# A change to a kernel

A Trainium2 kernel in raw Bass. Each change is traced through the code before it is run; then its result is given, and at the end why.

## The inputs

From the reference program:

~~~python
kernel_name = 'mk_recurrent_d2_jaxref_r8_bc4d9f'
~~~

The reference program's inputs, by name, type and shape:

~~~text
L0_attn_x: float32 [16, 256, 128]
L0_attn_gamma: float32 [128]
L0_attn_w_q: float32 [128, 1024]
L0_attn_w_kv: float32 [128, 2048]
L0_attn_null_kv: float32 [16, 4, 64]
L0_attn_q_scale: float32 [64]
L0_attn_k_scale: float32 [64]
L0_attn_w_out: float32 [1024, 128]
L0_ffn_gate_W: float32 [128, 8]
L0_ffn_gate_b: float32 [8]
L0_ffn_W1: float32 [8, 128, 512]
L0_ffn_b1: float32 [8, 512]
L0_ffn_W2: float32 [8, 512, 128]
L0_ffn_b2: float32 [8, 128]
L1_attn_Wq: float32 [128, 128]
L1_attn_Wk: float32 [128, 128]
L1_attn_Wv: float32 [128, 128]
L1_attn_Wfc: float32 [128, 128]
L1_attn_bfc: float32 [128]
L1_attn_gamma: float32 [128]
L1_attn_beta: float32 [128]
L1_ffn_Wg: float32 [128, 8]
L1_ffn_W1: float32 [8, 128, 512]
L1_ffn_b1: float32 [8, 512]
L1_ffn_W2: float32 [8, 512, 128]
L1_ffn_b2: float32 [8, 128]
~~~

## The kernel

This version passes the check below. Parts that the changes do not touch are left out, as marked.

~~~python
import concourse.bass as bass
from concourse import mybir
from contextlib import ExitStack
F32, I32 = mybir.dt.float32, mybir.dt.int32
ACT, ALU, AX = mybir.ActivationFunctionType, mybir.AluOpType, mybir.AxisListType
NB, N, D = 16, 256, 128
P = 128
T = NB * N
NT = T // P
H, DH = 16, 64
HC = H // 2
NNULL = 2
E, DFF = 8, 512
FC = DFF // P
BLK = 256
# ... lines 16 to 27 left out
ROW = D + 1
# ... lines 29 to 34 left out
NPAIR = H // 2
NU, NQ = 12, 8
# ... lines 37 to 45 left out
def ring_uses(g, part, more):
    return [u for u in RING_USES[g][part] if u[2] <= more]
def step_uses(b, g, part):
    more = min(2, NB - 1 - b) if isinstance(b, int) else 2
    extra = {(1, 1): "xt", (3, 1): "lg"}.get((g, part)) if isinstance(b, int) and b >= FB + 3 else None
# ... lines 51 to 58 stand in the diff
for _b in range(NB):
    for _u in step_order(_b):
        RING_AT[_b, _u] = RING_START + len(RING_AT)
RING_ALL = RING_START + len(RING_AT)
UNITS = [(0, 0), (0, 1), (0, 2), (0, 3), (1, 0), (1, 1), (1, 2), (1, 3), (0, 4), (0, 5), (1, 4), (1, 5)]
def block_kernel(nc, a):
# ... lines 65 to 70 left out
    with ctx:
# ... lines 72 to 75 left out
        bank = [ctx.enter_context(nc.psum_tensor(f"bank{i}", [P, 512], F32)) for i in range(8)]
        RING, SBANK, TBANK, MISC, OB = bank[0:2], bank[2:4], bank[4:6], bank[6], bank[7]
        const = sb("const", [P, C_END])
        ident, tri = const[:, C_ID:C_ID + P], const[:, C_TRI:C_TRI + P]
        nbias = const[:, C_NB:C_NB + 64]
        mask1 = const[:, C_M1:C_M1 + 256]
        ones = sb("ones", [P, P])
        fill = sb("fill", [P, FILL])
        pidx = sb("pidx", [P, 1])
        XN = sb("XN", [P, NT, ROW])
        RA = sb("RA", [P, NT * D])
        RS_ = sb("RS_", [P, NT, D])
        small = sb("small", [P, 640])
        qscale, gamma0, gamma1, beta1 = (small[:, i:i + 1] for i in range(4))
        kscale = small[:, 4:5]
        gateb = small[:, 8:16]
        wn = small[:, 16:48]
        bfc = small[:, 48:176]
        MV = small[:, 176:240].rearrange("p (n s) -> p n s", s=2)
        VE, RSTD, T1, T2 = (small[:, 240 + 32 * i:272 + 32 * i] for i in range(4))
        G1W, G2W = small[:, 368:400], small[:, 400:432]
        ST6 = small[:, 432:624].rearrange("p (n s) -> p n s", s=6)
        gw1, gw0 = small[:, 624:632], small[:, 632:640]
# ... lines 99 to 101 left out
        arena = sb("arena", [P, ARENA])
# ... lines 103 to 111 left out
        kT = take(2 * HC * N).rearrange("p (i c n) -> p i c n", i=2, c=HC)
        alibi = take(H * N).rearrange("p (h n) -> p h n", h=H)
        wqkv = take(3 * H * DH)
        Vt = take(2 * 2 * H * DH).rearrange("p (i t n) -> p i t n", i=2, t=2)
        OT0 = take(NPAIR * N).rearrange("p (c n) -> p c n", c=NPAIR)
        OT1 = take(NPAIR * N).rearrange("p (c n) -> p c n", c=NPAIR)
        OT = (OT0, OT1)
        wo0 = take(HC * D).rearrange("p (c n) -> p c n", c=HC)
        nvT = take(HC * 2 * H).rearrange("p (c n) -> p c n", c=HC)
        nvw = take(D, 2 * H)
        SPb = take(2 * 768).rearrange("p (i n) -> p i n", i=2)
        PTb = take(2 * 768).rearrange("p (i n) -> p i n", i=2)
        rB = take(NPAIR * N).rearrange("p (c n) -> p c n", c=NPAIR)
        xa = take(2 * N).rearrange("p (i n) -> p i n", i=2)
# ... lines 126 to 129 left out
        nkT = take(2 * H)
# ... lines 131 to 139 left out
        cT = take(N, 48)
# ... lines 141 to 147 stand in the diff
        at[0] = 0
# ... lines 149 to 171 left out
        GA = arena[:, 4096 + 1024 + 1600:4096 + 1024 + 1600 + 2 * NT * D].rearrange("p (k t n) -> p k t n", k=2, t=NT)
# ... lines 173 to 181 left out
        FFN0 = ffn_buffers(XNf[:, 0:SIZES[0]], spare[:, 0:SIZES[1]], spare[:, SIZES[1]:SIZES[1] + SIZES[2]],
                           RSf[:, 1536:1536 + SIZES[3]], RSf[:, 1536 + SIZES[3]:1536 + SIZES[3] + SIZES[4]],
                           RA[:, 0:SIZES[5]], RA[:, SIZES[5]:SIZES[5] + SIZES[6]])
        at[0] = 4096 + 1024 + 1600 + 2 * NT * D
# ... lines 186 to 194 stand in the diff
            "sn_full", "s_full", "scores_seen", "ttr_done", "sn_step", "exp_done", "nsub_done", "pn_done", "den_step", "pt_full",
            "pt_evac", "comb_ready", "comb_seen", "sp_seen", "comb_full", "comb_evac", "recip_out", "recip_in", "o_full", "o_evac", "o_scaled",
            "y_full", "y_evac",
            *[f"rows_in{q}" for q in range(NBUF)], *[f"w_in{q}" for q in range(NBUF)], "xT_full", "xT_evac", "h_full", "gelu_done",
# ... lines 199 to 202 left out
        class Chain:
            def __init__(self, eng, s):
                self.eng, self.s, self.n = eng, s, 0
            def __call__(self, ins):
                ins.then_inc(self.s, 1)
# ... lines 208 to 223 left out
        def rsqrt(eng, link, out, x, t1, t2, seed=True, rounds=3):
# ... lines 225 to 249 left out
        def norm_twice(v, link, src, i0, n):
            for i in range(i0, i0 + n):
                ins = v.bn_stats(ST6[:, i], src[:, i])
            link(ins)
            for i in range(i0, i0 + n):
                ins = v.bn_aggr(MV[:, i], ST6[:, i])
            link(ins)
            s = slice(i0, i0 + n)
            v.tensor_scalar(VE2[:, 0, s], MV[:, s, 1], EPS, None, ALU.add)
            link(v.tensor_scalar(VE2[:, 1, s], MV[:, s, 1], 1.0 + EPS, EPS * EPS, ALU.mult, ALU.add))
            rsqrt(v, link, RSTD2[:, :, s], VE2[:, :, s], T3[:, :, s], T4[:, :, s])
            v.scalar_tensor_tensor(out=NMR2[:, :, s], in0=MV[:, s, 0].unsqueeze(1).to_broadcast([P, 2, n]), scalar=-1.0,
                                   in1=RSTD2[:, :, s], op0=ALU.mult, op1=ALU.mult).then_inc(S["stats_ready"], 1)
        def first_norm(act, i0, n, stats):
            act.wait_ge(S["stats_ready"], stats)
            for i in range(i0, i0 + n):
                act.activation(XN[:, i, 0:D], RS_[:, i], ACT.Identity, bias=NMR2[:, 0, i:i + 1], scale=RSTD2[:, 0, i:i + 1])\
                   .then_inc(S["xn_ready"], 1)
        def second_norm(v, i0, n, stats):
            v.wait_ge(S["stats_ready"], stats)
            for i in range(i0, i0 + n):
                v.tensor_scalar(XN2[:, i], RS_[:, i], MV[:, i, 0:1], RSTD2[:, 1, i:i + 1], ALU.subtract, ALU.mult)\
                 .then_inc(S["xn2_ready"], 1)
# ... lines 273 to 277 left out
        te = lambda x: x.rearrange("p (t e) -> p t e", e=E)
        et = lambda x: x.rearrange("p (e t) -> p e t", e=E)
        cc = lambda lo, n: const[:, lo:lo + n]
        def masks(v, link, mem, M1):
            LG, EQ, TOT, INC, MX, KM, PZ, CNT, CMP = mem
            w8 = cc(C_W8, E).unsqueeze(1).to_broadcast([P, NT, E])
            up = lambda x: x.unsqueeze(2).to_broadcast([P, NT, E])
            link(v.tensor_reduce(MX, te(LG), AX.X, ALU.max))
            link(v.tensor_tensor(te(EQ), te(LG), up(MX), ALU.is_equal))
            link(v.tensor_tensor(te(EQ), te(EQ), w8, ALU.mult))
            link(v.tensor_reduce(KM, te(EQ), AX.X, ALU.max))
            v.tensor_tensor(te(M1), te(EQ), up(KM), ALU.is_equal).then_inc(S["mask_ready"], 1)
        def totals(v, mem, keep, before, total):
            TOT = mem[2]
            v.wait_ge(S["rank_full"], 1)
            v.tensor_copy(keep, before[:, 0:256])
            v.tensor_copy(et(TOT), te(total[:, 0:256]).rearrange("p t e -> p e t")).then_inc(S["rank_evac"], 1)
            v.wait_ge(S["rank_evac"], 1)
# ... lines 296 to 326 left out
            v.tensor_copy(slots[:, 0, :], KM).then_inc(S["slots_ready"], 1)
# ... lines 328 to 355 left out
            v.tensor_copy(RUN, ranked[:, 2 * E * n:2 * E * (n + 1)]).then_inc(S["rank_evac"], 1)
            link(v.tensor_reduce(VAL[:, t0:t0 + n].rearrange("p t k -> p (t k)"), te(EQ2[:, 0:2 * E * n]), AX.X, ALU.add))
            v.tensor_copy(slots[:, 0, t0:t0 + n], VAL[:, t0:t0 + n, 0])
            v.tensor_scalar(slots[:, 1, t0:t0 + n], VAL[:, t0:t0 + n, 1], -1.0, None, ALU.mult).then_inc(S["slots_ready"], 1)
# ... lines 360 to 416 left out
        def ffn_sync(sp, layer, nblk, base, scattered, first_rows=None):
# ... lines 418 to 427 left out
            def step(j, q):
                sp.wait_ge(S["xT_evac"], j + (base + 1))
                load_rows(j + NBUF, q)
                sp.wait_ge(S["ye_evac"], j + (base + 1))
                load_weights(j + NBUF, q)
# ... lines 433 to 467 left out
        def ffn_tensor(pe, layer, nblk, base, counts):
            XT, HB, YB = bank[0:2], bank[2:6], bank[6:8]
# ... lines 470 to 492 left out
            def step(j, q, i, more=2):
                if more >= 2:
                    turn(j + 2, (q + 2) % NBUF, i + (q + 2) // NBUF)
                if more >= 1:
                    up(j + 1, (q + 1) % NBUF, i + (q + 1) // NBUF)
                down(j, q)
# ... lines 499 to 507 left out
        def ffn_scalar(act, layer, nblk, base, counts):
            HB = bank[2:6]
# ... lines 510 to 535 left out
        def ffn_vector(v, layer, nblk, base, counts):
            XT, YB = bank[0:2], bank[6:8]
# ... lines 538 to 544 left out
            def add_b2(j, q, i):
                v.wait_ge(S["ye_full"], j + (base + 1))
                v.wait_ge(S[f"w_in{q}"], (i + (counts[q] + 1)) * 32)
                v.tensor_tensor(yb[:, q, :].rearrange("p (t d) -> p t d", t=2),
                                YB[q % 2][:, 0:2 * D].rearrange("p (t d) -> p t d", t=2),
                                b2b[:, q].unsqueeze(1).to_broadcast([P, 2, D]), ALU.add).then_inc(S["ye_evac"], 1)
# ... lines 551 to 554 left out
            def step(j, q, i, more=True):
                if not layer and not (isinstance(j, int) and j == 0):
                    silu2(j - 1, (q + NBUF - 1) % NBUF)
                if more:
                    evac_x(j + 2, (q + 2) % NBUF, i + (q + 2) // NBUF)
                add_b2(j, q, i)
# ... lines 561 to 566 left out
            for j in range(m, nblk):
                step(j, j % NBUF, j // NBUF, more=j + 2 < nblk)
            if not layer:
                silu2(nblk - 1, (nblk - 1) % NBUF)
# ... lines 571 to 580 stand in the diff
        first_tile = lambda m: 2 * SETS[m][0]
        set_tiles = lambda m: slice(2 * SETS[m][0], 2 * SETS[m][-1] + 2)
# ... lines 583 to 587 left out
        def _(sp):
            def load_x(h):
                s = slice(*XPART[h:h + 2])
                sp.dma_start(RS_[:, s], x_v[:, s]).then_inc(S[f"x_in{h}"], 16)
# ... lines 592 to 599 stand in the diff
                sp.dma_start(kscale[64 * h:64 * h + 64], a["L0_attn_k_scale"].unsqueeze(1)).then_inc(S["scales_in"], 16)
# ... lines 601 to 610 stand in the diff
            sp.dma_start(xe[1][NOROWS:NOROWS + BLK, :].rearrange("(p r) d -> p (r d)", p=P), fill[:, :]).then_inc(S["filled"], 16)
            def fill_part(i):
# ... lines 613 to 615 left out
                sp.dma_start(flat[i * n:i * n + 16 * k].rearrange("(p r) d -> p r d", p=16),
                             fill[0:16, :].unsqueeze(1).to_broadcast([16, k, FILL])).then_inc(S["filled"], 16)
            def load_xa(b, p):
                sp.dma_start(xa[:, p], RA[:, RB(b)]).then_inc(S[f"xa_in{p}"], 16)
            def next_xa(b, p):
                sp.wait_ge(S["sn_full"], b + 2)
                sp.wait_ge(S["ring_full"], ring_use(b, ("unit", NU - 1, 1)) + 1)
                load_xa(b + 3, 1 - p)
            def spread(b):
# ... lines 625 to 627 left out
                sp.dma_start(rdd, cT[2 * H:3 * H, :]).then_inc(S["recip_out"], 16)
# ... lines 629 to 685 left out
        def _(pool):
# ... lines 687 to 691 left out
            pool.memset(c15, 1.5).then_inc(S["c15_ready"], 1)
            pool.wait_ge(S["c15_ready"], 2)
            def squares(a_, use, slots=range(NQ)):
                for i in slots:
                    t, k = UNITS[i]
                    pool.wait_ge(S["ring_evac"], use(i) + 1)
                    if i >= 2:
                        pool.wait_ge(S["ss_done"], a_ * NQ + (i - 1))
                    r = raw[:, t, 512 * k:512 * k + 512]
                    pool.tensor_tensor(sq[:, i % 2], r, r, ALU.mult).then_inc(S["sq_done"], 1)
            def normalise(a_):
# ... lines 703 to 708 left out
                        pool.tensor_tensor(out, i0, i1, op).then_inc(S["newton"], 1)
                        n += 1
                        pool.wait_ge(S["newton"], a_ * 12 + n)
                for t in range(2):
                    for k in range(4):
                        pool.tensor_tensor(raw[:, t, 512 * k:512 * k + 512].rearrange("p (h d) -> p h d", d=DH),
# ... lines 715 to 720 stand in the diff
            def scale_out(b, p):
# ... lines 722 to 726 left out
            def residual0(m, k):
                t = set_tiles(m)
                if k == 0:
                    pool.wait_ge(S[f"x1_in{m % 2}"], (m // 2 + 1) * 32)
                    pool.wait_ge(S["y_evac"], 2 * SETS[m][-1] + 2)
                    ins = pool.tensor_tensor(RS_[:, t], RS_[:, t], XN[:, t, 0:D], ALU.mult)
                else:
                    pool.wait_ge(S["gated"], 2 * m + 1)
                    ins = pool.tensor_tensor(xr[:, t], xr[:, t], RS_[:, t], ALU.add)
                ins.then_inc(S["gated"], 1)
            def norm_root(m):
# ... lines 738 to 740 left out
                pool.tensor_scalar(T1[:, s], MV[:, s, 0], -1.0, None, ALU.mult).then_inc(S["root_step"], 1)
# ... lines 742 to 758 left out
            def step(b, tiles=(), normalised=False, group=None, choice=0):
                p = b % 2
                tiles = list(tiles)
                if b + 1 < NB and not normalised:
                    normalise(b + 1)
                if b + 2 < NB:
                    squares(b + 2, lambda i: ring_use(b, ("unit", i, 2)), range(2))
                if b > FB + 1:
                    norm_root(b - FB - 2)
                if b:
                    scale_out(b - 1, 1 - p)
                for i in range(2, NQ):
                    if b + 2 < NB:
                        squares(b + 2, lambda i: ring_use(b, ("unit", i, 2)), (i,))
                    if group is not None:
                        send_rows(group, choice, *((i - 2, i - 1) if i < 6 else (2 * i - 8, 2 * i - 6)))
                    n = 1 + (i > 5)
                    scatter_rows(pool, 0, 0, tiles[:n], "scattered")
                    tiles = tiles[n:]
                    if b > FB and i >= 6:
                        residual0(b - FB - 1, i - 6)
# ... lines 780 to 785 stand in the diff
            normalise(FB + 2)
# ... lines 787 to 804 left out
            def product(q):
                sl = slice(4 * q, 4 * q + 4)
                pool.wait_ge(S["silu_done"], q + 1)
                pool.tensor_tensor(RS_[:, sl], RS_[:, sl], GA[:, 0, sl], ALU.mult).then_inc(S["mixed_in"], 1)
            pool.wait_ge(S["attn1_done"], NT // 4)
            for q in range(8):
# ... lines 811 to 843 stand in the diff
                M = M12[:, t0:t0 + n].rearrange("p t k e -> p (t k e)")
                pe.wait_ge(S["mask_ready"], 2 + g)
                pe.wait_ge(S["rank_evac"], 1 + g)
                pe.matmul(out[:, 0:w].rearrange("p (t e) -> p t e", e=2 * E), ident, RUN.unsqueeze(1).to_broadcast([P, n + 1, 2 * E]),
# ... lines 848 to 851 left out
                mm.then_inc(S["rank_full"], 1)
            def turn1(m, out):
                t0, n = first_tile(m), 2 * len(SETS[m])
                pe.wait_ge(S["xn_ready"], NT + t0 + n)
# ... lines 856 to 858 left out
            def logits1(m, out):
                t0, n = first_tile(m), 2 * len(SETS[m])
                pe.wait_ge(S["gate1_in"], 16)
                for i in range(n):
# ... lines 863 to 872 stand in the diff
                    pe.wait_ge(S["ring_evac"], n - 1)
                if use[0] == "unit":
                    t, k = UNITS[use[1]]
                    mm = pe.matmul(RING[bnk][:, :], xa[:, p, t * P:(t + 1) * P], wqkv[:, 512 * k:512 * k + 512],
# ... lines 877 to 879 left out
                elif use[0] == "lg":
                    pe.wait_ge(S["ring_evac"], ring_use(b, ("xt", use[1], 0)) + 1)
                    mm = logits1(use[1], RING[bnk])
                else:
                    t, k = use[1] // 4, use[1] % 4
                    pe.wait_ge(S["qn_done"], b * NQ + (use[1] + 1 + NQ))
# ... lines 886 to 942 left out
            def step(b, p, i, more=2, before=True, flushed=False):
                g = RANK_STEP.get(b) if isinstance(b, int) else None
                def ring(c, part):
                    for use in step_uses(b, c, part):
                        if use == ("unit", 0, 2):
                            pe.wait_ge(S[f"xa_in{p}"], (i + 1) * 16)
                        ring_in(use, ring_bank(b, use), b, (p + use[2]) % 2)
                for c in range(NPAIR):
                    if c + 1 < NPAIR:
                        pe.wait_ge(S["ttr_done"], b * 16 + (2 * c + 2))
                        scores(p, c + 1)
                    elif more:
                        pe.wait_ge(S["ttr_done"], b * 16 + 16)
                        pe.wait_ge(S["ring_evac"], ring_use(b, ("qk", NQ - 1, 1)) + 1)
                        scores(1 - p, 0)
                    if c:
                        weigh(b, p, c - 1)
                    elif before and not flushed:
                        weigh(b - 1, 1 - p, NPAIR - 1)
                    ring(c, 0)
                    turn_p(b, c)
                    if c == 0 and before and not flushed:
                        turn_comb(b - 1)
                    if c == 3 and more:
                        if before:
# ... lines 968 to 1017 stand in the diff
            step(1, 1, 0)
            with pe.Fori(0, (FB - 1) // 2) as i:
                step(i * 2 + 2, 0, i + 1)
                step(i * 2 + 3, 1, i + 1)
# ... lines 1022 to 1024 left out
            pe.wait_ge(S["ring_evac"], ring_use(FB, ("unit", NU - 1, 1)) + 1)
# ... lines 1026 to 1028 left out
            for b in range(FB + 1, NB):
                step(b, b % 2, b // 2, more=min(2, NB - 1 - b), flushed=b == FB + 1)
            finish(NB - 1, 1)
            QK, OB1, SC, VB, RT, PT = bank[0:2], bank[2], bank[3], bank[4], bank[5], bank[7]
# ... lines 1033 to 1039 stand in the diff
                if b:
                    pe.wait_ge(S["v1_evac"], b)
# ... lines 1042 to 1081 left out
                                   start=True, stop=True)
                mm.then_inc(S["fc_full"], 1)
# ... lines 1084 to 1090 stand in the diff
            pe.wait_ge(S["pt_evac"], 16 * NB)
            pe.wait_ge(S["comb_evac"], NB)
# ... lines 1093 to 1116 left out
            pe.wait_ge(S["rank_evac"], 5)
# ... lines 1118 to 1123 left out
            pe.wait_ge(S["rank_evac"], 6)
# ... lines 1125 to 1135 left out
            ffn_tensor(pe, 1, NBLK1, NBLK0, loads1)
# ... lines 1137 to 1153 stand in the diff
            def logits1(m, src):
                t0, n = first_tile(m), 2 * len(SETS[m])
                return act.activation(LG[:, E * t0:E * (t0 + n)], src[:, 0:E * n], ACT.Copy)
            def ring_out(use, n_use, bnk, p):
# ... lines 1158 to 1160 left out
                if kind == "unit":
                    t, k = UNITS[n]
                    dst = raw[:, t, 512 * k:512 * k + 512] if k < 4 else Vt[:, p, t, 512 * (k - 4):512 * (k - 3)]
                    ins = act.activation(dst, src[:, :], ACT.Copy)
                elif kind in ("xt", "lg"):
                    ins = (tokens1 if kind == "xt" else logits1)(n, src)
                else:
                    t, k = n // 4, n % 4
                    s4 = src[:, :].rearrange("p (c n) -> p c n", c=4)
                    if k < 2:
                        ins = act.activation(qT[:, p, 4 * k:4 * k + 4, t * P:(t + 1) * P], s4, ACT.Copy, scale=qscale)
                    else:
                        ins = act.activation(kT[:, p, 4 * (k - 2):4 * (k - 2) + 4, t * P:(t + 1) * P], s4, ACT.Copy)
                ins.then_inc(S["ring_evac"], 1)
            def probs(b, p, c, k):
                act.wait_ge(S["ttr_done"], b * 16 + (2 * c + k + 1))
                h = 2 * c + k
                for t in range(2):
                    w = SPb[:, c % 2, 384 * k + P * t:384 * k + P * t + P * (t + 1)]
                    ins = act.activation(w, w, ACT.Exp, bias=nm[:, p, 16 * t + h:16 * t + h + 1], scale=-1.0,
                                         accum_out=den[:, p, 16 * t + h:16 * t + h + 1])
                ins.then_inc(S["exp_done"], 1)
# ... lines 1183 to 1185 left out
            def out_evac(b, p, i):
                act.wait_ge(S["o_full"], b * 4 + (i + 1))
                act.activation(OT[p][:, 2 * i:2 * i + 2], OB[:, :].rearrange("p (c n) -> p c n", c=2), ACT.Copy)\
# ... lines 1189 to 1195 stand in the diff
                for c in range(NPAIR):
                    if c == 0 and before:
                        out_evac(b - 1, 1 - p, 3)
                    elif c and c % 2 == 0:
                        out_evac(b, p, c // 2 - 1)
                    if c + 1 < NPAIR:
                        probs(b, p, c + 1, 0)
                    elif more:
                        probs(b + 1, 1 - p, 0, 0)
                    ring(c, 0)
                    if c + 1 < NPAIR:
                        probs(b, p, c + 1, 1)
                    elif more:
                        probs(b + 1, 1 - p, 0, 1)
                    if c == NPAIR - 1:
                        null_probs(b)
# ... lines 1212 to 1236 stand in the diff
            ffn_scalar(act, 0, NBLK0, 0, loads0)
            for b in range(FB + 1, NB):
# ... lines 1239 to 1248 stand in the diff
                act.wait_ge(S["qkv1_full"], b + 1)
                if b >= 2:
                    act.wait_ge(S["s1_full"], b - 1)
                act.activation(qk1[:, p], bank[p][:, :], ACT.Copy).then_inc(S["qk1_evac"], 1)
                if b >= 4:
                    act.wait_ge(S["o1_done"], b - 3)
                act.activation(v1[:, b % 4], bank[4][:, 0:N], ACT.Copy).then_inc(S["v1_evac"], 1)
# ... lines 1256 to 1322 left out
        def _(v):
            link = Chain(v, S["dve_step"])
            def sums(a_, i):
                t, k = UNITS[i]
                v.wait_ge(S["sq_done"], a_ * NQ + (i + 1))
                v.tensor_reduce(ss[:, t, 8 * k:8 * k + 8], sq[:, i % 2].rearrange("p (h d) -> p h d", d=DH),
                                AX.X, ALU.add).then_inc(S["ss_done"], 1)
            def seeds(a_):
                x, y, half = (m[:, :, :].rearrange("p t n -> p (t n)") for m in (ss, rn, xh))
                v.wait_ge(S["ss_done"], (a_ + 1) * NQ)
                v.tensor_scalar(x, x, 1e-24, None, ALU.max).then_inc(S["seed_step"], 1)
                v.wait_ge(S["seed_step"], a_ * 2 + 1)
                v.tensor_scalar(half, x, -0.5, None, ALU.mult)
                v.tensor_scalar(y.bitcast(I32), x.bitcast(I32), 1, None, ALU.logical_shift_right)\
                 .then_inc(S["seed_step"], 1)
# ... lines 1338 to 1374 stand in the diff
            def token_ids():
# ... lines 1376 to 1381 stand in the diff
                for t in range(2):
                    ins = v.tensor_tensor(snr[:, 32 * t:32 * t + 32].rearrange("p (h n) -> p h n", n=2),
                                          MISC[:, 32 * t:32 * t + 32].rearrange("p (h n) -> p h n", n=2),
                                          rn[:, t, 0:H].unsqueeze(2).to_broadcast([P, H, 2]), ALU.mult)
                ins.then_inc(S["sn_step"], 1)
# ... lines 1387 to 1392 left out
            def rows_max(b, p, c):
                v.wait_ge(S["s_full"], b * NPAIR + (c + 1))
                v.sem_inc(S["scores_seen"], 1)
                for k in range(2):
                    h = 2 * c + k
                    for t in range(2):
                        n = P * (t + 1)
                        ins = v.tensor_tensor_reduce(out=SPb[:, c % 2, 384 * k + P * t:384 * k + P * t + n],
# ... lines 1401 to 1403 left out
                    ins.then_inc(S["ttr_done"], 1)
            def turned(b, c):
# ... lines 1406 to 1412 left out
            def denominators(b, p):
# ... lines 1414 to 1419 left out
                v.reciprocal(comb[:, :, 2 * H:3 * H], dsum.rearrange("p (t h) -> p t h", t=2)).then_inc(S["rd1_done"], 1)
                v.wait_ge(S["rd1_done"], b + 1)
                for t in range(2):
                    ins = v.tensor_tensor(comb[:, t, 0:2 * H].rearrange("p (h n) -> p h n", n=2),
                                          pn[:, 32 * t:32 * t + 32].rearrange("p (h n) -> p h n", n=2),
                                          comb[:, t, 2 * H:3 * H].unsqueeze(2).to_broadcast([P, H, 2]), ALU.mult)
                ins.then_inc(S["comb_ready"], 1)
            def comb_out(b):
                v.wait_ge(S["comb_full"], b + 1)
                v.tensor_copy(cT, MISC[0:3 * H, 0:N]).then_inc(S["comb_evac"], 1)
# ... lines 1430 to 1433 left out
            def norm_rows(m):
                i0, n = first_tile(m), 2 * len(SETS[m])
                v.wait_ge(S["gated"], 2 * m + 2)
                for i in range(i0, i0 + n):
                    ins = v.bn_stats(ST6[:, i], xr[:, i])
                link(ins)
                for i in range(i0, i0 + n):
                    ins = v.bn_aggr(MV[:, i], ST6[:, i])
# ... lines 1442 to 1455 stand in the diff
                    elif more:
                        rows_max(b + 1, 1 - p, 0)
                    if c == 3 and isinstance(b, int) and b in RANK_STEP:
# ... lines 1459 to 1481 left out
                    if c == NPAIR - 1:
                        denominators(b, p)
# ... lines 1484 to 1499 stand in the diff
            comb_out(FB)
# ... lines 1501 to 1519 left out
            def residual(b):
# ... lines 1521 to 1525 left out
                for t in range(2):
                    ins = v.scalar_tensor_tensor(out=RS_[:, 2 * b + t], in0=OB1[:, t * D:(t + 1) * D],
# ... lines 1528 to 1627 left out
    alibi = np.zeros((P, H, N), np.float32)
# ... lines 1629 to 1643 left out
    nkp = np.zeros((2 * H, P), np.float32)
    nvT = np.zeros((P, HC, 2 * H), np.float32)
# ... lines 1646 to 1665 left out
~~~

## The check

Each version is built for the chip and then run in the instruction-level simulator with its race detector on. The run must end, and the outputs must be finite and agree with the reference within bounds. A version can fail by a data race, a semaphore race, a deadlock, NaN or inf, wrong values, a read of memory that it has not written, or a refusal by the build. The simulator fills memory that was never written with NaN and refuses most reads of bytes that still belong to an earlier tile.

## Change 1, to the kernel above

~~~diff
--- before.py
+++ after.py
@@ -51,8 +51,8 @@
     return ring_uses(g, part, more) + ([(extra, b - FB - 3, 0)] if extra else [])
 def step_order(b):
     return [u for g in range(NPAIR) for part in (0, 1) for u in step_uses(b, g, part)]
-RING_FIRST = [("unit", u, 0) for u in range(NU)] + [("qk", s, 0) for s in range(8)] + \
-             [("unit", u, 1) for u in range(8)]
+RING_FIRST = [("unit", u, 0) for u in range(NU)] + [("qk", 0, 0)] + \
+             [use for i in range(1, 8) for use in (("qk", i, 0), ("unit", i - 1, 1))] + [("unit", 7, 1)]
 RING_START = len(RING_FIRST)
 RING_STEP = len(step_order(0))
 RING_AT = {}
@@ -141,7 +141,6 @@
         attn_end = at[0]
         wqT = OT0[:, :, :].rearrange("p c n -> p (c n)")[:, 0:HC * P].rearrange("p (c n) -> p c n", c=HC)
         XN2 = qT[:, :, :, :].rearrange("p i c n -> p (i c n)").rearrange("p (t n) -> p t n", t=NT)
-        XNT = kT[:, :, :, :].rearrange("p i c n -> p (i c n)")
         pre = rB[:, :, :].rearrange("p c n -> p (c n)")[:, 0:10 * NT].rearrange("p (i j n) -> p i j n", i=5, j=2)
         nkp = rB[:, :, :].rearrange("p c n -> p (c n)")[0:2 * H, 512:640]
         VE2, RSTD2, T3, T4, NMR2 = (pre[:, i] for i in range(5))
@@ -186,9 +185,9 @@
         FFN1 = ffn_buffers(*[take(n) for n in SIZES])
         FFNB = (FFN0, FFN1)
         th = RA[:, SIZES[5] + SIZES[6]:SIZES[5] + SIZES[6] + 4 * D].rearrange("p (i n) -> p i n", i=2)
-        LG0 = RS_[:, :, :].rearrange("p t d -> p (t d)")[:, 1024:]
+        LG0 = OT1[:, :, :].rearrange("p c n -> p (c n)")
         S = {n: sem(n) for n in (
-            "const_in", "x_in0", "x_in1", "x_in2", "gate_in", "gate1_in", "gamma_in", "qkv_in", "scales_in", "w_in", "zero_done", "xe_zero", "ones_ready", "c15_ready", "dve_step",
+            "const_in", "x_in0", "x_in1", "x_in2", "gate_in", "gate1_in", "gamma_in", "wq_in", "wkv_in", "wq_scaled", "wkv_scaled", "nkp_in", "alibi_in", "lg_read", "scales_in", "w_in", "zero_done", "xe_zero", "ones_ready", "c15_ready", "dve_step",
             "stats_ready", "xn_ready", "xn2_ready", "tok_T", "tok_evac", "tok2_T", "tok2_evac", "logits_full", "lg_evac", "mask_ready",
             "rank_full", "rank_evac", "scale_ready", "nk_ready", "nk_full", "nk_evac", "wqT_full", "wqT_evac", "wn_full", "wn_evac", "owner_ready", "slots_ready", "scattered",
             "xa_in0", "xa_in1", "ring_full", "ring_evac", "sq_done", "ss_done", "seed_done", "newton", "qn_done", "seed_step", "pn_scaled",
@@ -571,10 +570,10 @@
         loads0 = (0,) * NBUF
         loads1 = tuple((NBLK0 + NBUF - 1 - q) // NBUF for q in range(NBUF))
         M1_0 = LG0[:, 256 * 2:256 * 3]
-        mem0 = [LG0[:, 0:256], LG0[:, 256:512], LG0[:, 1280:1536], LG0[:, 1792:2048], LG0[:, 2304:2336], LG0[:, 2336:2368],
-                LG0[:, 2400:2432], LG0[:, 2432:2496], LG0[:, 2496:2816]]
+        mem0 = [LG0[:, 0:256], LG0[:, 256:512], LG0[:, 768:1024], LG0[:, 1024:1280], LG0[:, 1280:1312], LG0[:, 1312:1344],
+                LG0[:, 1344:1376], LG0[:, 1376:1440], LG0[:, 1440:1760]]
         CNT0, CMP0 = mem0[7:9]
-        RANK0 = LG0[:, 2816:3072]
+        RANK0 = LG0[:, 1760:2016]
         xr = RA[:, :].rearrange("p (t d) -> p t d", d=D)
         XPART = (0, 4, 16, NT)
         SETS = [(0, 1), (2, 3), (4, 5), (6, 7)] + [(b,) for b in range(8, NB - 2)] + [(NB - 2, NB - 1)]
@@ -592,8 +591,9 @@
             load_x(0)
             sp.dma_start(gamma0, a["L0_attn_gamma"].unsqueeze(1)).then_inc(S["gamma_in"], 16)
             sp.dma_start(const[:, :], a["const"]).then_inc(S["const_in"], 16)
-            sp.dma_start(wqkv[:, 0:H * DH], a["L0_attn_w_q"]).then_inc(S["qkv_in"], 16)
-            sp.dma_start(wqkv[:, H * DH:3 * H * DH], a["L0_attn_w_kv"]).then_inc(S["qkv_in"], 16)
+            sp.dma_start(wqkv[:, 0:H * DH], a["L0_attn_w_q"]).then_inc(S["wq_in"], 16)
+            sp.dma_start(wqkv[:, H * DH:3 * H * DH], a["L0_attn_w_kv"]).then_inc(S["wkv_in"], 16)
+            sp.dma_start(nkp, a["nkp"]).then_inc(S["nkp_in"], 16)
             load_x(1)
             for h in range(2):
                 sp.dma_start(qscale[64 * h:64 * h + 64], a["L0_attn_q_scale"].unsqueeze(1)).then_inc(S["scales_in"], 16)
@@ -601,10 +601,9 @@
             load_x(2)
             sp.dma_start(gateb, a["L0_ffn_gate_b"].unsqueeze(0).to_broadcast([P, E])).then_inc(S["gate_in"], 16)
             sp.dma_start(gw0, a["L0_ffn_gate_W"]).then_inc(S["gate_in"], 16)
-            sp.dma_start(nkp, a["nkp"]).then_inc(S["w_in"], 16)
             sp.dma_start(nvT, a["nvT"]).then_inc(S["w_in"], 16)
             sp.dma_start(wo0, a["L0_attn_w_out"].rearrange("(c p) n -> p c n", p=P)).then_inc(S["w_in"], 16)
-            sp.dma_start(alibi, a["alibi"]).then_inc(S["w_in"], 16)
+            sp.dma_start(alibi, a["alibi"]).then_inc(S["alibi_in"], 16)
             sp.wait_ge(S["zero_done"], 2)
             sp.dma_start(xe[0].rearrange("r d -> (r d)").rearrange("(p r d) -> p r d", p=64, d=FILL),
                          fill[0:64, :].unsqueeze(1).to_broadcast([64, NBLK0 * BLK // 128, FILL])).then_inc(S["xe_zero"], 16)
@@ -715,6 +714,11 @@
                                            raw[:, t, 512 * k:512 * k + 512].rearrange("p (h d) -> p h d", d=DH),
                                            rn[:, t, 8 * k:8 * k + 8].unsqueeze(2).to_broadcast([P, 8, DH]),
                                            ALU.mult).then_inc(S["qn_done"], 1)
+            pool.wait_ge(S["gamma_in"], 16)
+            pool.wait_ge(S["wkv_in"], 16)
+            for k in range(2, 6):
+                w = wqkv[:, 512 * k:512 * k + 512]
+                pool.tensor_tensor(w, w, gamma0.to_broadcast([P, 512]), ALU.mult).then_inc(S["wkv_scaled"], 1)
             squares(0, lambda i: ring_use(-1, ("unit", i, 0)))
             normalise(0)
             squares(1, lambda i: ring_use(-1, ("unit", i, 1)))
@@ -780,6 +784,7 @@
             step(0)
             pool.wait_ge(S["xe_zero"], 16)
             pool.wait_ge(S["slots_ready"], 1)
+            pool.wait_ge(S["xn_ready"], NT)
             for b in range(1, FB):
                 step(b, range(8 * (b - 1), 8 * b))
             step(FB)
@@ -811,33 +816,24 @@
                 product(q)
         @block.tensor
         def _(pe):
-            def gate_logits(gw, XT, turned, out, groups):
-                def logits(g):
-                    pe.wait_ge(S["tok_evac"], g + 1)
-                    for i in range(4 * g, 4 * g + 4):
-                        mm = pe.matmul(out[:, E * i:E * i + E], XT[:, P * i:P * i + P], gw, start=True, stop=True)
-                    return mm
-                for g in groups:
-                    pe.wait_ge(S["xn_ready"], 4 * g + 4)
-                    if g >= 2:
-                        pe.wait_ge(S["tok_evac"], g - 1)
-                    for i in range(4):
-                        mm = pe.transpose(turned[g % 2][:, P * i:P * i + P], XN[:, 4 * g + i, 0:D], ident)
-                    mm.then_inc(S["tok_T"], 1)
-                    if g:
-                        pe.wait_ge(S["xn2_ready"], 4 * g + 4)
-                        if g >= 2:
-                            pe.wait_ge(S["tok2_evac"], g - 1)
-                        for i in range(4):
-                            mm = pe.transpose(TBANK[g % 2][:, P * i:P * i + P], XN2[:, 4 * g + i, :], ident)
-                        mm.then_inc(S["tok2_T"], 1)
-                    if g > groups[0]:
-                        logits(g - 1)
-                logits(groups[-1]).then_inc(S["logits_full"], 1)
+            def tokens(g):
+                pe.wait_ge(S["xn2_ready"], 4 * g + 4)
+                if g >= 2:
+                    pe.wait_ge(S["tok2_evac"], g - 1)
+                for i in range(4):
+                    mm = pe.transpose(TBANK[g % 2][:, P * i:P * i + P], XN2[:, 4 * g + i, :], ident)
+                mm.then_inc(S["tok2_T"], 1)
+            def logits(g):
+                pe.wait_ge(S["gate_in"], 32)
+                pe.wait_ge(S["tok2_evac"], g + 1)
+                x = RA[:, 512 * g:512 * g + 512] if g else xa[:, :, :].rearrange("p i n -> p (i n)")
+                for i in range(4):
+                    mm = pe.matmul(MISC[:, E * (4 * g + i):E * (4 * g + i + 1)], x[:, P * i:P * i + P], gw0, start=True, stop=True)
+                mm.then_inc(S["logits_full"], 1)
             def ranks(M1, before, total):
                 pe.wait_ge(S["mask_ready"], 1)
-                pe.matmul(before[:, 0:256], tri, M1, start=True, stop=True)
-                pe.matmul(total[:, 0:256], ones[:, :], M1, start=True, stop=True).then_inc(S["rank_full"], 1)
+                pe.matmul(before, tri, M1, start=True, stop=True)
+                pe.matmul(total, ones[:, :], M1, start=True, stop=True).then_inc(S["rank_full"], 1)
             def ranks1(g, out):
                 t0, n = group_tiles(g)
                 w = 2 * E * (n + 1)
@@ -863,10 +859,7 @@
                     mm = pe.matmul(out[:, E * i:E * i + E], RSf[:, P * (t0 + i):P * (t0 + i + 1)], gw1, start=True, stop=True)
                 return mm
             pe.wait_ge(S["const_in"], 16)
-            pe.wait_ge(S["xn2_ready"], 4)
-            for i in range(4):
-                mm = pe.transpose(TBANK[0][:, P * i:P * i + P], XN2[:, i, :], ident)
-            mm.then_inc(S["tok2_T"], 1)
+            tokens(0)
             def ring_in(use, bnk, b, p):
                 n = ring_use(b, use)
                 if not isinstance(n, int) or n >= 2:
@@ -968,50 +961,64 @@
                             pe.wait_ge(S["comb_evac"], b)
                         if g is not None:
                             pe.wait_ge(S["rank_evac"], 2 + g)
+                        if isinstance(b, int) and b == 0:
+                            pe.wait_ge(S["rank_evac"], 1)
                         null_scores(1 - p)
                     if c >= 4 and before:
                         if c == 4 and more:
                             pe.wait_ge(S["sn_step"], b * 3 + 4)
                         project(b - 1, 1 - p, (c - 4) // 2, c % 2)
                     ring(c, 1)
+                    if isinstance(b, int) and b == 0 and c == 1:
+                        ranks(M1_0, MISC[:, 0:256], MISC[:, 256:512])
                     if g is not None and c == 2:
                         pe.wait_ge(S["comb_evac"], b)
                         ranks1(g, MISC)
             def finish(b, p):
                 weigh(b, p, NPAIR - 1)
                 turn_comb(b)
-            pe.wait_ge(S["qkv_in"], 32)
+            def nulls():
+                pe.wait_ge(S["w_in"], 16 * 2)
+                pe.wait_ge(S["nk_ready"], 1)
+                pe.transpose(OB[:, 0:2 * H], nkp, ident[0:2 * H, 0:2 * H])
+                pe.wait_ge(S["ones_ready"], 1)
+                pe.matmul(OB[:, 2 * P:2 * P + 1], tri, ones[:, 0:1], start=True, stop=True)
+                for c in range(HC):
+                    mm = pe.matmul(OB[0:2 * H, P:2 * P], nvT[:, c], wo0[:, c], start=(c == 0), stop=(c == HC - 1))
+                mm.then_inc(S["nk_full"], 1)
+                for c in range(HC):
+                    mm = pe.transpose(SBANK[c // 4][:, P * (c % 4):P * (c % 4) + P], wqkv[:, P * c:P * c + P], ident)
+                mm.then_inc(S["wqT_full"], 1)
+            def null_weights():
+                pe.wait_ge(S["nk_evac"], 1)
+                pe.wait_ge(S["wqT_evac"], 1)
+                for c in range(HC):
+                    mm = pe.matmul(OB[:, 4 * c:4 * c + 4], wqT[:, c], nkT[:, 4 * c:4 * c + 4], start=True, stop=True)
+                mm.then_inc(S["wn_full"], 1)
             pe.wait_ge(S["tok2_evac"], 1)
             for use in RING_FIRST:
+                if use[0] == "unit" and use[2] == 0 and use[1] < 4 or use[1:] in ((8, 0), (9, 0)):
+                    k = UNITS[use[1]][1]
+                    pe.wait_ge(S["wq_scaled" if k < 2 else "wkv_scaled"], k % 2 + 1 if k < 2 else k - 1)
                 if use == ("qk", 0, 0):
-                    pe.wait_ge(S["gate_in"], 32)
-                    gate_logits(gw0, XNT, SBANK, MISC, range(4))
-                if use == ("unit", 0, 1):
-                    gate_logits(gw0, XNT, SBANK, MISC, range(4, NT // 4))
-                    pe.wait_ge(S["w_in"], 16 * 4)
-                    pe.wait_ge(S["nk_ready"], 1)
-                    pe.transpose(OB[:, 0:2 * H], nkp, ident[0:2 * H, 0:2 * H])
-                    pe.wait_ge(S["ones_ready"], 1)
-                    pe.matmul(OB[:, 2 * P:2 * P + 1], tri, ones[:, 0:1], start=True, stop=True)
-                    for c in range(HC):
-                        mm = pe.matmul(OB[0:2 * H, P:2 * P], nvT[:, c], wo0[:, c], start=(c == 0), stop=(c == HC - 1))
-                    mm.then_inc(S["nk_full"], 1)
-                    pe.wait_ge(S["tok2_evac"], NT // 4)
-                    for c in range(HC):
-                        mm = pe.transpose(TBANK[c // 4][:, P * (c % 4):P * (c % 4) + P], wqkv[:, P * c:P * c + P], ident)
-                    mm.then_inc(S["wqT_full"], 1)
-                if use == ("unit", 4, 1):
-                    pe.wait_ge(S["nk_evac"], 1)
-                    pe.wait_ge(S["wqT_evac"], 1)
-                    for c in range(HC):
-                        mm = pe.matmul(OB[:, 4 * c:4 * c + 4], wqT[:, c], nkT[:, 4 * c:4 * c + 4], start=True, stop=True)
-                    mm.then_inc(S["wn_full"], 1)
+                    nulls()
+                    tokens(1)
+                    logits(0)
+                    tokens(2)
+                    logits(1)
+                    tokens(3)
+                    logits(2)
+                    null_weights()
+                    logits(3)
                 ring_in(use, ring_bank(-1, use), -1, use[2])
-            pe.wait_ge(S["ones_ready"], 1)
-            ranks(M1_0, *SBANK)
+                if use[0] == "unit" and use[2] == 1 and use[1] >= 3:
+                    if use[1] < 7:
+                        tokens(use[1] + 1)
+                    if use[1] > 3:
+                        logits(use[1])
+            pe.wait_ge(S["lg_read"], 1)
             pe.wait_ge(S["wn_evac"], 1)
             null_scores(0)
-            pe.wait_ge(S["rank_evac"], 1)
             pe.wait_ge(S["ring_evac"], ring_use(-1, ("qk", NQ - 1, 0)) + 1)
             scores(0, 0)
             step(0, 0, 0, before=False)
@@ -1033,7 +1040,7 @@
             def qkv1(b):
                 p = b % 2
                 if b >= 12:
-                    pe.wait_ge(S["tok_evac"], NT // 4 + min(b - 12, 2) + 1)
+                    pe.wait_ge(S["tok_evac"], min(b - 12, 2) + 1)
                 x = RSf[:, b * N:(b + 1) * N]
                 pe.matmul(QK[p][:, 0:N], wq1, x, start=True, stop=True)
                 pe.matmul(QK[p][:, N:2 * N], wk1, x, start=True, stop=True)
@@ -1084,7 +1091,7 @@
             def turn_last(m):
                 turn1(m, RT).then_inc(S["tok_T"], 1)
             def logits_last(m):
-                pe.wait_ge(S["tok_evac"], NT // 4 + m - len(SETS) + 4)
+                pe.wait_ge(S["tok_evac"], m - len(SETS) + 4)
                 logits1(m, RT).then_inc(S["logits_full"], 1)
             pe.wait_ge(S["l1w_in"], 16 * 7)
             pe.wait_ge(S["ring_evac"], RING_ALL)
@@ -1137,17 +1144,15 @@
         @block.scalar
         def _(act):
             act.wait_ge(S["gamma_in"], 16)
-            act.wait_ge(S["tok2_T"], 1)
-            act.activation(xa[:, :, :].rearrange("p i n -> p (i n)"), TBANK[0][:, :], ACT.Copy, scale=gamma0)\
-               .then_inc(S["tok2_evac"], 1)
-            def tokens_out(groups):
-                for g in groups:
-                    act.wait_ge(S["tok_T"], g + 1)
-                    act.activation(XNT[:, 512 * g:512 * g + 512], SBANK[g % 2][:, :], ACT.Copy).then_inc(S["tok_evac"], 1)
-                    if g:
-                        act.wait_ge(S["tok2_T"], g + 1)
-                        act.activation(RA[:, 512 * g:512 * g + 512], TBANK[g % 2][:, :], ACT.Copy, scale=gamma0)\
-                           .then_inc(S["tok2_evac"], 1)
+            act.wait_ge(S["wq_in"], 16)
+            for k in range(2):
+                w = wqkv[:, 512 * k:512 * k + 512]
+                act.activation(w, w, ACT.Copy, scale=gamma0).then_inc(S["wq_scaled"], 1)
+            def tokens_out(g):
+                act.wait_ge(S["tok2_T"], g + 1)
+                dst = RA[:, 512 * g:512 * g + 512] if g else xa[:, :, :].rearrange("p i n -> p (i n)")
+                act.activation(dst, TBANK[g % 2][:, :], ACT.Copy).then_inc(S["tok2_evac"], 1)
+            tokens_out(0)
             def tokens1(m, src):
                 t0, n = first_tile(m), 2 * len(SETS[m])
                 return act.activation(RSf[:, P * t0:P * (t0 + n)], src[:, 0:P * n], ACT.Copy)
@@ -1189,7 +1194,7 @@
                    .then_inc(S["o_evac"], 1)
             def second_layer_norm(m):
                 normalise_tiles(act, xr, XN[:, :, 0:D], first_tile(m), 2 * len(SETS[m]), 4 + m, S["xn_ready"])
-            def step(b, p, more=2, before=True, x1=None):
+            def step(b, p, more=2, before=True, x1=None, first=False):
                 def ring(c, part):
                     for use in step_uses(b, c, part):
                         ring_out(use, ring_use(b, use), ring_bank(b, use), (p + use[2]) % 2)
@@ -1212,25 +1217,28 @@
                     ring(c, 1)
                     if c == 4 and x1:
                         second_layer_norm(x1 - 1)
+                    if first and c < 5:
+                        first_norm(act, 12 + 4 * c, 4, 3 if c else 2)
             for use in RING_FIRST:
                 if use == ("unit", 4, 0):
                     first_norm(act, 0, 4, 1)
                 if use == ("qk", 0, 0):
-                    first_norm(act, 4, 12, 2)
-                    tokens_out(range(4))
-                    act.wait_ge(S["scale_ready"], 1)
-                if use == ("unit", 0, 1):
-                    first_norm(act, 16, NT - 16, 3)
-                    tokens_out(range(4, NT // 4))
                     act.wait_ge(S["wqT_full"], 1)
                     for o in range(2):
-                        ins = act.activation(wqT[:, 4 * o:4 * o + 4], TBANK[o][:, :].rearrange("p (c n) -> p c n", c=4),
+                        ins = act.activation(wqT[:, 4 * o:4 * o + 4], SBANK[o][:, :].rearrange("p (c n) -> p c n", c=4),
                                              ACT.Copy)
                     ins.then_inc(S["wqT_evac"], 1)
+                    first_norm(act, 4, 8, 2)
+                    for g in range(1, 4):
+                        tokens_out(g)
+                    act.wait_ge(S["scale_ready"], 1)
                 ring_out(use, ring_use(-1, use), ring_bank(-1, use), use[2])
+                if use[0] == "unit" and use[2] == 1 and 3 <= use[1] < 7:
+                    tokens_out(use[1] + 1)
             for k in range(2):
                 probs(0, 0, 0, k)
-            step(0, 0, before=False)
+            step(0, 0, before=False, first=True)
+            act.wait_ge(S["slots_ready"], 1)
             step(1, 1)
             pairs(act, 2, FB, step)
             out_evac(FB, FB % 2, 3)
@@ -1239,10 +1247,10 @@
                 step(b, b % 2, more=min(2, NB - 1 - b), before=b > FB + 1, x1=b - FB - 1)
             out_evac(NB - 1, 1, 3)
             def turn_last(m):
-                act.wait_ge(S["tok_T"], NT // 4 + m - len(SETS) + 4)
+                act.wait_ge(S["tok_T"], m - len(SETS) + 4)
                 tokens1(m, bank[5]).then_inc(S["tok_evac"], 1)
             def logits_last(m):
-                act.wait_ge(S["logits_full"], 2 + m - len(SETS) + 4)
+                act.wait_ge(S["logits_full"], NT // 4 + m - len(SETS) + 4)
                 logits1(m, bank[5]).then_inc(S["lg_evac"], 1)
             def evac_qkv1(b):
                 p = b % 2
@@ -1338,37 +1346,26 @@
                 v.wait_ge(S["seed_step"], a_ * 2 + 2)
                 v.tensor_scalar(y.bitcast(I32), y.bitcast(I32), -1.0, RSQRT_MAGIC,
                                 ALU.mult, ALU.add).then_inc(S["seed_done"], 1)
+            R = 2 * H
             v.wait_ge(S["x_in0"], 16)
             norm_twice(v, link, RS_, 0, 4)
             second_norm(v, 0, 4, 1)
-            v.wait_ge(S["x_in1"], 16)
-            norm_twice(v, link, RS_, 4, 12)
-            v.wait_ge(S["scales_in"], 64)
-            link(v.tensor_scalar(T1[:, 0:1], qscale, kscale, 8.0, ALU.mult, ALU.mult))
-            v.tensor_copy(qscale, T1[:, 0:1]).then_inc(S["scale_ready"], 1)
-            for i in range(NQ):
-                sums(0, i)
-            seeds(0)
-            second_norm(v, 4, 12, 2)
-            v.wait_ge(S["x_in2"], 16)
-            norm_twice(v, link, RS_, 16, NT - 16)
-            second_norm(v, 16, NT - 16, 3)
-            v.wait_ge(S["scale_ready"], 1)
-            v.wait_ge(S["w_in"], 16 * 4)
-            v.wait_ge(S["xn_ready"], 4)
-            R = 2 * H
-            nk2 = RS_[0:R, 0, :]
+            v.wait_ge(S["nkp_in"], 16)
+            nk2 = PTb[0:R, 0, 0:P]
             link(v.tensor_tensor(nk2, nkp, nkp, ALU.mult))
             link(v.tensor_reduce(VE[0:R, 0:1], nk2, AX.X, ALU.add))
             link(v.tensor_scalar(VE[0:R, 0:1], VE[0:R, 0:1], 1e-24, None, ALU.max))
             rsqrt(v, link, RSTD[0:R, 0:1], VE[0:R, 0:1], T1[0:R, 0:1], T2[0:R, 0:1])
             v.tensor_scalar(nkp, nkp, RSTD[0:R, 0:1], None, ALU.mult).then_inc(S["nk_ready"], 1)
-            v.wait_ge(S["logits_full"], 2)
-            v.wait_ge(S["gate_in"], 32)
-            link(v.tensor_tensor(mem0[0].rearrange("p (t e) -> p t e", e=E),
-                                 MISC[:, 0:256].rearrange("p (t e) -> p t e", e=E),
-                                 gateb.unsqueeze(1).to_broadcast([P, NT, E]), ALU.add))
-            masks(v, link, mem0, M1_0)
+            v.wait_ge(S["scales_in"], 64)
+            link(v.tensor_scalar(T1[:, 0:1], qscale, kscale, 8.0, ALU.mult, ALU.mult))
+            v.tensor_copy(qscale, T1[:, 0:1]).then_inc(S["scale_ready"], 1)
+            v.wait_ge(S["scale_ready"], 1)
+            v.wait_ge(S["x_in1"], 16)
+            norm_twice(v, link, RS_, 4, 12)
+            for i in range(NQ):
+                sums(0, i)
+            seeds(0)
             v.wait_ge(S["nk_full"], 1)
             v.tensor_scalar(nkT, OB[:, 0:R], qscale, None, ALU.mult)
             link(v.tensor_copy(pidx[:, :], OB[:, 2 * P:2 * P + 1]))
@@ -1376,6 +1373,21 @@
                 return v.tensor_scalar(XN[:, :, D].bitcast(I32), const[:, C_JJ:C_JJ + NT], float(P), pidx[:, :], ALU.mult, ALU.add)
             token_ids()
             v.tensor_copy(nvw, OB[0:R, P:2 * P]).then_inc(S["nk_evac"], 1)
+            second_norm(v, 4, 12, 2)
+            v.wait_ge(S["x_in2"], 16)
+            norm_twice(v, link, RS_, 16, NT - 16)
+            v.wait_ge(S["wn_full"], 1)
+            v.tensor_copy(wn, OB[:, 0:R]).then_inc(S["wn_evac"], 1)
+            second_norm(v, 16, NT - 16, 3)
+            def first_logits():
+                v.wait_ge(S["logits_full"], NT // 4)
+                v.wait_ge(S["gate_in"], 32)
+                link(v.tensor_tensor(T2, RSTD2[:, 0], VE2[:, 1], ALU.mult))
+                link(v.tensor_tensor(T2, T2, RSTD2[:, 1], ALU.mult))
+                v.tensor_tensor(te(mem0[0]), te(MISC[:, 0:256]), T2.unsqueeze(2).to_broadcast([P, NT, E]), ALU.mult)\
+                 .then_inc(S["lg_read"], 1)
+                v.wait_ge(S["lg_read"], 1)
+                link(v.tensor_tensor(te(mem0[0]), te(mem0[0]), gateb.unsqueeze(1).to_broadcast([P, NT, E]), ALU.add))
             def null_scores(b, p):
                 v.wait_ge(S["sn_full"], b + 1)
                 v.wait_ge(S["newton"], b * 12 + 12)
@@ -1442,14 +1454,17 @@
                 ins.then_inc(S["rows_known"], 1)
             def step(b, p, more=2, routing=False, before=True, flushed=False, x1=None):
                 for c in range(NPAIR):
-                    if routing and c == 1:
+                    if routing and c == 0:
+                        masks(v, link, mem0, M1_0)
+                    if routing and c == 2:
+                        totals(v, mem0, RANK0, MISC[:, 0:256], MISC[:, 256:512])
                         v.wait_ge(S["ones_ready"], 1)
                         counts(v, link, mem0)
-                    if routing and c == 2:
+                    if routing and c == 4:
                         blocks(v, link, CNT0[:, 0:8], CNT0[:, 8:16], CNT0[:, 16:24], CNT0[:, 24:32], CMP0)
-                    if routing and c == 3:
+                    if routing and c == 5:
                         owners(v, link, 0, CNT0[:, 16:24], CMP0, mem0[1][0:1, 0:NJ])
-                    if routing and c == 5:
+                    if routing and c == 6:
                         rows(v, link, mem0, M1_0, RANK0)
                     if c + 1 < NPAIR:
                         rows_max(b, p, c + 1)
@@ -1484,16 +1499,15 @@
                         if before:
                             y_out(b - 1, 1)
             SUMS = {2: (0,), 3: (1,), 4: (2, 3), 5: (4, 5), 6: (6, 7)}
-            for i in range(4):
+            for i in range(6):
                 sums(1, i)
-            v.wait_ge(S["wn_full"], 1)
-            v.tensor_copy(wn, OB[:, 0:R]).then_inc(S["wn_evac"], 1)
-            for i in range(4, NQ):
+            first_logits()
+            for i in range(6, NQ):
                 sums(1, i)
-            totals(v, mem0, RANK0, *SBANK)
+            seeds(1)
             null_scores(0, 0)
+            v.wait_ge(S["alibi_in"], 16)
             rows_max(0, 0, 0)
-            seeds(1)
             step(0, 0, routing=True, before=False)
             step(1, 1)
             pairs(v, 2, FB, step)
~~~

### Trace

1. Hunks in order.
- RING_FIRST interleaves ("qk", i, 0) with ("unit", i-1, 1).
- XNT (over kT) goes away. LG0 moves from RS_ to OT1, and mem0, RANK0 are repacked.
- Semaphores: qkv_in is split into wq_in and wkv_in; wq_scaled, wkv_scaled, nkp_in, alibi_in, lg_read are new.
- SP: new increments on those loads; w_in now counts two loads.
- Pool: scales wqkv columns k = 2..5 by gamma0, and waits xn_ready NT before scattering.
- PE: gate_logits is replaced by tokens(g) on TBANK and logits(g) on MISC; ranks moves to step 0, c == 1, on MISC; nulls puts wqT on SBANK.
- ACT: scales q weights, evacuates only XN2 turns, runs first_norm inside step 0, waits slots_ready before step 1.
- tok_T, tok_evac, logits_full bases change.
- DVE: null key work moves forward, first_logits is new, masks and totals move into step 0, and seeds(1) moves ahead of null_scores(0, 0).

2. Ring. Old length 12 + 8 + 8 = 28; new 12 + 1 + 14 + 1 = 28, so bank parity and RING_START hold. Does unit i-1 of block 1 overwrite raw too early? Unit 0 writes raw[:, 0, 0:512], read by qk 0, issued before it on PE; matmuls complete in program order (the Trainium skill, "TensorE: Matmul & The Clock Gate"), and ACT evacuates after ring_full. Unit 3 follows qk 3 and qk 4; unit 7 comes last. Closed.

3. Weight scaling thresholds. Units 0, 1 have k = 0, 1 and wait wq_scaled 1, 2. Units 2, 3 wait wkv_scaled 1, 2. Units 8, 9 have k = 4, 5 and wait 3, 4. Pool increments in order k = 2, 3, 4, 5, giving 1..4. The operands are SBUF, legal for Pool. wqT is turned from the scaled q weights while xa no longer carries gamma, so xa @ wn keeps its value.

4. LG0 space. OT1 has 8 * 256 = 2048 columns; mem0 ends at 1440 + 320 = 1760 and RANK0 at 2016. The first later writer of OT1 is out_evac(1, 1, 0), behind `act.wait_ge(S["slots_ready"], 1)`. Whether owners keeps its row in mem0[1] afterwards lies in omitted lines.

5. XN2 over qT. Tiles 0..15 are qT[:, 0]. tokens(1..3) precede qk 0 on PE, so its evacuation into qT[:, 0] follows their reads. Tiles 16..31 are qT[:, 1]; tokens(4..7) precede step 0. Safe on the printed lines.

6. Prologue progress. PE: units 0..11, then nulls, which needs w_in 32 (two loads) and nk_ready, early on DVE. DVE takes sums(0, 0..7), seeds(0), nk_full, nk_evac, then second_norm(4, 12). That lets tokens(1) see xn2_ready 8. ACT evacuates wqT, then runs tokens_out(1..3). null_weights sees nk_evac and wqT_evac; wn_full releases DVE to second_norm(16, 16). In the middle, tokens(6) waits tok2_evac 5, from tokens_out(4) after ring_out of unit 3. Last, logits(7) waits 8, from tokens_out(7) after ring_out of unit 6. No cycle appears.

7. MISC. logits_full reaches 8 = NT // 4, first_logits reads and raises lg_read, and PE waits it before null_scores(0). ranks then writes all 512 columns after mask_ready 1; masks follows null_scores(0, 0) on DVE, so the null scores have been read. PE null_scores at c == 3 waits rank_evac 1. The second start=True in that bank clears bits, not data. Closed.

8. Gate arithmetic. XN2 uses RSTD2[1]; T2 = RSTD2[0] * VE2[1] * RSTD2[1] restores the first norm. Correct up to rounding.

9. first_norm in step 0: 4..11 earlier, then 12, 16, 20, 24, 28 for c = 0..4, ending at 32. It reads NMR2 in rB; spread(0) can refill rB only after comb_evac, which needs head pair 7's probabilities, later on ACT. Ordered.

10. seeds(1). New DVE order:
`for i in range(6, NQ): sums(1, i)`, `seeds(1)`, `null_scores(0, 0)`.
seeds takes `for m in (ss, rn, xh)` and views each as [:, :, :] with no block parity, so rn is one buffer. It writes y, which is rn: a shift of ss, then the magic seed, ending in seed_done. Does null_scores(0, 0) still need rn of block 0? It waits sn_full 1 and `v.wait_ge(S["newton"], b * 12 + 12)` = 12, then multiplies MISC by `rn[:, t, 0:H]` for t = 0, 1. Yes: this is block 0's inverse norm. Previously seeds(1) stood after this read.

11. Could anything hold rn stable or separate? Newton count 12 was reached by normalise(0), so that wait passes at once. Pool, after squares(1, ...), enters step(0), where `if b + 1 < NB and not normalised` runs normalise(1). Its twelve `pool.tensor_tensor(out, i0, i1, op)` raise newton to 24, and the product afterwards multiplies raw by `rn[:, t, 8 * k:8 * k + 8]`. The out list is omitted, but DVE supplies only the seed in rn, so the refined root can only come from these Pool operations into rn. Pool is released by the second seed_done, raised before the DVE read. Nothing printed makes Pool await sn_step or the DVE read.

12. Ordering on both sides: the DVE read waits newton 12, not 24, so it is not after Pool's writes. Pool's writes follow seed_done, not the read, so they are not after it either. They are unordered accesses to SBUF rn[:, t, 0:16]. DVE meanwhile waits for sn_full 1, which leaves Pool free to write. Even without overlap the value would be block 1's seed or root, applied to block 0's null scores.

13. Remaining: xa reload for block 2. logits(0) reads both halves of xa, and null_scores(0) reads xa[:, 0] later still; the first load's waits are omitted. tok_evac and logits_full bases drop by 8 and rise from 2 to 8 consistently in printed places. alibi_in is waited before rows_max(0, 0, 0).

14. Weighing. The missing order on rn exists on every schedule and comes in the prologue. Wrong null scores for block 0 would follow from the same move, but the race detector should meet the Pool write against the DVE read first. The forecast is a data race on rn between Pool's normalise(1) and DVE's null_scores(0, 0).

Verdict before the run: it fails with a data race (chance of passing: 4 in 100).

### Result

The version failed with a data race.

~~~text
RaceCondition: Single-core race (core 0)
READ(arena) without proper synchronization with prior op WRITE(arena) which is DVE instruction #192, but this READ is only synchronized with DVE instructions through #191.
Prior Instruction I-10559 : DVE TensorScalarPtr wait:S[seed_step]>=4 out=[dt.int32@arena_set+37376:[[38840, 128], [1, 64]]] in=[dt.int32@arena_set+37376:[[38840, 128], [1, 64]], -1, 1597463007] op0=AluOpType.mult reverse0=False op1=AluOpType.add reverse1=False apply_transpose=False is_tensor_scalar_addr=False is_scalar_tensor_tensor=False is_tensor_tensor_scan=False negate_second_output=False  update:S[seed_done]++1
Current Instruction I-10562 : DVE TensorTensor wait:S[newton]>=12 out=[dt.float32@arena_set+37736:[[38840, 128], [1, 32]]] in=[dt.float32@bank6_set:[[512, 128], [1, 32]], dt.float32@arena_set+37376:[[38840, 128], [1, 16], [0, 2]]] op=AluOpType.mult 
~~~

## Trying a fix

Step 10 found it. I-10559 is the last write of `seeds(1)` (`seed_step` 4, offset 37376, all 64 of `rn`); I-10562, waiting `newton` 12, reads its first 16 in `null_scores(0, 0)`. A wait alone would keep block 1's seed; the read must come first.

~~~diff
--- before.py
+++ after.py
@@ -1505,6 +1505,6 @@
             for i in range(6, NQ):
                 sums(1, i)
+            null_scores(0, 0)
             seeds(1)
-            null_scores(0, 0)
             v.wait_ge(S["alibi_in"], 16)
             rows_max(0, 0, 0)
~~~

Block 0's null scores now read `rn` before the seeds of block 1 replace it, and Pool's `normalise(1)` stays behind `seed_done`. PE reaches `sn_full` 1 without `seeds(1)`, so no cycle appears, and the counts stay. The remaining risk is a fault that the race hid, in the reuse of OT1 or `xa`, or a missing wait in the left-out lines. The printed orders look closed, so a pass is likelier. Chance of passing: 82 in 100.

The patched version passed the check.

The pass confirms, in the simulator, that reading `rn` before `seeds(1)` removes the race and leaves right values; the version was not run on a chip. The patch cures the fault. It gives up having `seeds(1)` ahead of the null scores but keeps it ahead of `rows_max(0, 0, 0)`. A second `rn` buffer would be another place to mend. The forecast that `normalise(1)` "stays behind `seed_done`" rests on left-out lines.

## Why change 1 failed

The deciding rule, from the message and the Trainium skill's VectorE page: program order on DVE does not by itself make a read-after-write safe, and here the read had no wait on the second `seed_done` that the seed write raises. Before the change the read of `rn` stood ahead of the seed write, so it took block 0's root, and the second `seed_done` came after it.

A chip would be harmed too (not run): even a write that has landed leaves a value of the wrong block in `rn`.

The trace in hindsight. Step 10 decided it.

Step 14 is false on the pair: "the race detector should meet the Pool write against the DVE read first". The reported pair is DVE's own seed write against DVE's read. Step 12 paired the read with Pool alone and never tested the seed write for a same-engine wait.

Steps 11 and 12 rested partly on left-out lines of `normalise`; the result leaves the Pool race unconfirmed. In the patched version DVE's seed write comes after the read; that Pool's writes do too rests on its left-out wait for `seed_done`. The pass settles, for the simulator, the doubts left in steps 4 and 13 about `owners` and the `xa` reload.

To carry over. When a refill of a single-buffered value is moved ahead of a reader on the same engine, check which block's value the reader needs and whether its wait covers the new write. On VectorE, queue order alone does not cover a read-after-write.
